# A change to a kernel

A Trainium2 kernel in raw Bass. Each change is traced through the code before it is run; then its result is given, and at the end why.

## The inputs

From the reference program:

~~~python
kernel_name = 'mk_conv_attn_hybrid_d2_conv_nhwc768_r4_7e7bc7'
~~~

The reference program's inputs, by name, type and shape:

~~~text
x: float32 [8, 32, 32, 192]
L0_conv_qkv_w: float32 [192, 576]
L0_conv_qkv_b: float32 [576]
L0_conv_proj_w: float32 [192, 192]
L0_conv_proj_b: float32 [192]
L0_conv_rel_pos_h: float32 [63, 16]
L0_conv_rel_pos_w: float32 [63, 16]
L1_attn_Wq: float32 [192, 192]
L1_attn_bq: float32 [192]
L1_attn_Wk: float32 [192, 192]
L1_attn_bk: float32 [192]
L1_attn_Wv: float32 [192, 192]
L1_attn_bv: float32 [192]
L1_ffn_W1: float32 [16, 192, 192]
L1_ffn_b1: float32 [16, 192]
L1_ffn_W2: float32 [16, 192, 192]
L1_ffn_b2: float32 [16, 192]
L1_ffn_Wg: float32 [16, 192]
L1_ffn_bg: float32 [16]
~~~

## The kernel

This version passes the check below. Parts that the changes do not touch are left out, as marked.

~~~python
from contextlib import ExitStack
import concourse.bass as bass
import numpy as np
from concourse import mybir
F32 = mybir.dt.float32
F16 = mybir.dt.float16
I32 = mybir.dt.int32
ALU = mybir.AluOpType
ACT = mybir.ActivationFunctionType
AX = mybir.AxisListType
P = 128
B, HI, WI, C = 8, 32, 32, 192
L = HI * WI
T = B * L
NH, HD = 12, 16
GH = 4
NG = NH // GH
STEPS = B * NG
CC = C // 2
KT = L // P
QH = L // 512
VW = 2 * HD
REL = HI + WI
PAIR = 2 * L
ROUNDS = T // PAIR
NCH = 3
GROUPS = 32
MAXSCALE = 64.0
E_N = 16
def make_identity(nc, pool, ident, done):
    nc.gpsimd.memset(ident[:, :], 0.0).then_inc(done, 1)
    pool.wait_ge(done, 1)
    nc.gpsimd.affine_select(out=ident[:, :], in_=ident[:, :], compare_op=ALU.not_equal, fill=1.0,
                            base=0, pattern=[[-1, P]], channel_multiplier=1).then_inc(done, 1)
def attention(nc, name, rel, scale, QK, RL, RLH, VN, OD, onehot_dram, head, early=None):
    QR = (3 if rel else 4) * HD
    R = QR + (2 * WI if rel else 0)
    RH = R + 1
    KR = RH + (8 if rel else 0)
    NA = 2 if rel else 1
    MR = 64
    BLK = QH * KT
    UNITS = GH * KT
    HALVES = 2 * UNITS
    PER_BLK = HALVES // BLK
    MAXBLK = BLK - 3
    EARLY = PER_BLK * (BLK - MAXBLK)
    ITERS = STEPS // 2
    with ExitStack() as ctx:
        def sb(n, shape, dt):
            return ctx.enter_context(nc.sbuf_tensor(f"{name}_{n}", shape, dt))
        def sem(n):
            return ctx.enter_context(nc.semaphore(f"{name}_{n}"))
# ... lines 54 to 61 left out
        KM = [head.KM, sb("kmax1", [P, 2, L], F16)]
        V = [sb(f"v{i}", [P, KT, GH, VW], F32) for i in range(2)]
        PT = sb("probs", [P, 2, GH, 512], F32)
        MX = [head.MX, sb("halfmax1", [P, UNITS, 2], F32)]
        MC, MT, ident = head.MC, head.MT, head.ident
        OT = sb("outT", [P, QH, 512], F32)
        RC = sb("recip", [P, 4 * GH, 1], F32)
        OS = sb("out", [P, QH, 4 * GH, HD], F32)
        psS = ctx.enter_context(nc.psum_tensor(f"{name}_psS", [P, 4, 512], F32))
        psR = ctx.enter_context(nc.psum_tensor(f"{name}_psR", [P, 3, 512], F32))
        psO = ctx.enter_context(nc.psum_tensor(f"{name}_psO", [P, 512], F32))
        const_done = sem("const_done")
        const_dma = sem("const_dma")
        const_km = [head.const_km, sem("const_km1")]
        loaded = [sem(f"loaded{i}") for i in range(2)]
        loadedm = [head.loadedm, sem("loadedm1")]
        relrow = [sem(f"relrow{c}") for c in range(2)]
        mrow = sem("mrow")
        scores = sem("scores")
        exped = sem("exped")
        pvdone = sem("pvdone")
        ring_full = sem("ring_full")
        ring_free = sem("ring_free")
        maxed = sem("maxed")
        otc = sem("otc")
        recips = sem("recips")
        paced = sem("paced")
        stored = [sem(f"stored{i}") for i in range(QH)]
        TERMS = ((0, 0), (0, 1), (1, 0)) if rel else ((0, 0), (0, 1), (1, 0), (1, 1))
        NLOAD = ((NA + 1) * 3 + NA * 3 + 2) if rel else 2 * 4 + 2
        NLOADM = 2 * (2 + 2 + 3) if rel else 2 * 2 * 4
        NROW = NA
        CONSTS = 16 * 2 * (11 if rel else 1)
        NREL = 6
        SCORES, PVS, HALFS = 2 * BLK, BLK, QH
        def jobs_of(u, first, last):
            after = [[] for _ in range(BLK + 1)]
            for blk in range(BLK):
                offset, j = (1, EARLY + PER_BLK * blk) if blk < MAXBLK else (2, PER_BLK * (blk - MAXBLK))
                if not (last and u + offset >= 2):
                    after[blk] += [("max", j + i, offset) for i in range(PER_BLK)]
            if not (last and u == 1):
                after[MAXBLK].insert(2, ("rows",))
            after[KT + 2].append(("back", 0, 0))
            if not (first and u == 0):
                after[2].append(("back", -1, 1))
            if last and u == 1:
                after[BLK].append(("back", 0, 1))
            return after
        FIRST = [("max", j, 0) for j in range(HALVES)] + [("rows",)] + [("max", j, 1) for j in range(EARLY)]
        PROLOGUE = len(FIRST)
        def number(first, last):
            at, out = 0, []
            for u in range(2):
                after = []
                for js in jobs_of(u, first, last):
                    after.append([(at + n, j) for n, j in enumerate(js)])
                    at += len(js)
                out.append(after)
            return out, at
        JOBS_FIRST, N_FIRST = number(True, False)
        JOBS, N_BODY = number(False, False)
        JOBS_LAST, _ = number(False, True)
        BASE0 = PROLOGUE
        BASE1 = PROLOGUE + N_FIRST
        def base_of(i):
            return BASE1 + (i - 1) * N_BODY
# ... lines 129 to 140 left out
        def max_of(j):
            r, half, p, qt = j % 2, j // 2 % 2, j // 4 % 2, j // 8
            return r, half, p, qt, r * 16 + p * 8 + qt
        block = ctx.enter_context(nc.Block())
# ... lines 145 to 163 left out
            def load_values(s, buf, part):
                x = slice(KT // 2 * part, KT // 2 * part + KT // 2)
                pool.dma_start(V[buf][:, x, :, :], VN[s][:, x, :, :]).then_inc(loaded[buf], 16)
# ... lines 167 to 207 left out
            def step(s, u, last):
                for blk in range(BLK):
                    pool.wait_ge(pvdone, s * PVS + blk + 2)
                    nc.gpsimd.sem_inc(paced, 1)
                    if not last:
                        load_maxima(s + 2, u, blk)
                    load(s + 1, 1 - u, blk)
# ... lines 215 to 220 left out
            def row_of_maxima(buf, free):
                sp.wait_ge(ring_free, free)
                for c in range(NA):
                    sp.dma_start(A[buf][c][R:R + 1, :, :].rearrange("o h (t q) -> o (h t) q", q=P), MT[:, :])\
                      .then_inc(mrow, 16)
# ... lines 226 to 231 left out
            def store(s, qh, base, n):
                sp.wait_ge(ring_free, base + n + 4)
                sp.dma_start(OD[s][:, 4 * qh:4 * qh + 4, :],
                             OS[:, qh, :, :].rearrange("p (t h) d -> p t (h d)", t=4)).then_inc(stored[qh], 16)
# ... lines 236 to 294 left out
        def _(pe):
            def job(jn, j, base, slot, free, buf, halves, rows):
                pe.wait_ge(ring_free, base + free)
                if j[0] == "max":
                    r, half, p, qt, _ = max_of(j[1])
                    b = (buf + j[2]) % 2
                    at = slice(64 * r, 64 * r + MR)
                    mm = nc.tensor.matmul(psR[:, slot, :], AM[b][half][at, p, P * qt:P * qt + P],
                                          KM[b][at, p, 512 * half:512 * half + 512], start=True, stop=True)
                elif j[0] == "rows":
                    pe.wait_ge(maxed, rows + 1)
                    mm = nc.tensor.transpose(psR[0:UNITS, slot, 0:P], MC[:, :], ident[:, :])
                else:
                    pe.wait_ge(otc, halves + QH * j[1] + j[2] + 2)
                    for qt in range(4):
                        mm = nc.tensor.transpose(psR[:, slot, P * qt:P * qt + P],
                                                 OT[:, j[2], P * qt:P * qt + P], ident[:, :])
                mm.then_inc(ring_full, 1)
            def scores_pair(buf, kt, qh, pair, n, pairs):
                pe.wait_ge(exped, pairs + n + 1)
                for j in range(2):
                    keys, queries = slice(P * kt, P * kt + P), slice(512 * qh, 512 * qh + 512)
                    h = 2 * pair + j
                    mm = nc.tensor.matmul(psS[:, (2 * n + j) % 4, :], K[buf][:, h, keys], A[buf][kt % NA][:, h, queries],
                                          start=True, stop=True)
                mm.then_inc(scores, 1)
            def pv(buf, blk, blks, halves):
                kt, qh = blk % KT, blk // KT
                pe.wait_ge(exped, 2 * (blks + blk + 1) + 2)
                if kt == 0:
                    pe.wait_ge(otc, halves + qh + 1)
                for h in range(GH):
                    mm = nc.tensor.matmul(psO[32 * h:32 * h + 32, :], V[buf][:, kt, h, :], PT[:, blk % 2, h, :],
                                          start=(kt == 0), stop=(kt == KT - 1))
                mm.then_inc(pvdone, 1)
            def step(i, u, jobs, base, first, last, slot, free):
                s = 2 * i + u
                blks, halves = s * BLK, s * QH
                pe.wait_ge(mrow, s * (16 * NROW) + 16 * NROW)
                pe.wait_ge(loaded[u], i * (16 * NLOAD) + 16 * NLOAD)
                for blk in range(BLK):
                    kt, qh = blk % KT, blk // KT
# ... lines 337 to 377 left out
        def _(act):
            head.wait_projected(act)
            nc.scalar.sem_inc(exped, 2)
            nc.scalar.sem_inc(otc, 1)
            def copy_out(s, qh, before):
                act.wait_ge(pvdone, s * PVS + KT * (qh + 1) + 2)
                if before is not None:
                    act.wait_ge(ring_free, before + 4)
                nc.scalar.copy(OT[:, qh, :], psO[:, :]).then_inc(otc, 1)
            def step(i, u, first, last, before):
                s = 2 * i + u
                for n in range(2 * BLK):
                    blk, pair = n // 2, n % 2
                    act.wait_ge(scores, s * SCORES + n + 1)
                    act.wait_ge(pvdone, s * PVS + blk + 1)
                    b0 = 2 * n % 4
                    nc.scalar.activation(PT[:, blk % 2, 2 * pair:2 * pair + 2, :], psS[:, b0:b0 + 2, :], ACT.Exp,
                                         scale=scale).then_inc(exped, 1)
                    if n == 1 and not (first and u == 0):
                        copy_out(s - 1, 1, before(u - 1, 1))
                    if n == 2 * KT + 1:
                        copy_out(s, 0, before(u, 0))
                if last and u == 1:
                    copy_out(s, 1, before(u, 1))
            def before_first(u, qh):
                if u == 0:
                    return None
                return BASE0 + back_number(JOBS_FIRST, 0, 0, 0) if qh == 0 else BASE0 + back_number(JOBS_FIRST, 1, -1, 1)
            def before_in(base, prior, prior_jobs, jobs):
                def f(u, qh):
                    if qh == 0:
                        return base + back_number(jobs, 0, 0, 0) if u == 1 else prior + back_number(prior_jobs, 1, 0, 0)
                    if u == -1:
                        return prior + back_number(prior_jobs, 1, -1, 1)
                    return base + back_number(jobs, u, -1, 1)
                return f
            for u in range(2):
                step(0, u, True, False, before_first)
            step_1 = before_in(base_of(1), BASE0, JOBS_FIRST, JOBS)
# ... lines 417 to 425 left out
        def _(dve):
            nc.vector.sem_inc(pvdone, 2)
            nc.vector.sem_inc(ring_free, 3)
            def job(jn, j, base, slot, buf, steps):
                dve.wait_ge(ring_full, base + jn + 1)
                if j[0] == "max":
                    r, half, p, qt, unit = max_of(j[1])
                    mx = MX[(buf + j[2]) % 2]
                    nc.vector.tensor_reduce(mx[:, unit, half:half + 1], psR[:, slot, :], AX.X, ALU.max)\
                        .then_inc(ring_free, 1)
                    if j[1] == HALVES - 1:
                        dve.wait_ge(ring_free, base + jn + 4)
                        nc.vector.tensor_tensor(MC[:, :], mx[:, :, 0], mx[:, :, 1], ALU.max).then_inc(maxed, 1)
                elif j[0] == "rows":
                    if steps is not None:
                        dve.wait_ge(mrow, steps * (16 * NROW) + 16 * NROW)
                    nc.vector.tensor_scalar(MT[:, :], psR[0:UNITS, slot, 0:P], -1.0 / MAXSCALE, None, ALU.mult)\
                        .then_inc(ring_free, 1)
                else:
                    qh, half = j[2], steps * QH + j[1] * QH + j[2]
                    o = psR[:, slot, :].rearrange("p (x v) -> p x v", v=VW)
                    dve.wait_ge(ring_free, base + jn + 3)
                    nc.vector.reciprocal(RC[:, :, :], o[:, :, HD:HD + 1]).then_inc(recips, 1)
                    dve.wait_ge(recips, half + 1)
                    dve.wait_ge(stored[qh], steps * 16 + (16 * j[1] + 16))
                    nc.vector.tensor_tensor(OS[:, qh, :, :], o[:, :, 0:HD], RC[:, :, :].to_broadcast([P, 4 * GH, HD]),
                                            ALU.mult).then_inc(ring_free, 1)
            for n, j in enumerate(FIRST):
                job(n, j, 0, first_slot(n), 0, None)
            def step(i, u, jobs, base, slot):
                for js in jobs[u]:
                    for jn, j in js:
                        job(jn, j, base, slot(jn), u, 2 * i + u)
            for u in range(2):
                step(0, u, JOBS_FIRST, BASE0, lambda n: first_slot(BASE0 + n))
            with dve.Fori(1, ITERS - 1) as i:
                for u in range(2):
# ... lines 463 to 468 stand in the diff
    RX = 8
    EPS = 1e-5
    with ExitStack() as ctx:
        def sb(n, shape, dt=F32):
            return ctx.enter_context(nc.sbuf_tensor(f"{name}_{n}", shape, dt))
        def ps(n, shape):
            return ctx.enter_context(nc.psum_tensor(f"{name}_{n}", shape, F32))
        def sem(n):
            return ctx.enter_context(nc.semaphore(f"{name}_{n}"))
        def stored():
            return [sb(f"half{i}", [P, NCH, PAIR], F16) for i in range(2)], sb("v", [P, NT, NH, VW])
        if not first:
            HL, VT = stored()
            X = sb("x", [P, NT, C])
        XN = sb("xnT", [CC, 2, PAIR])
        QF = sb("qk", [P, NCH, PAIR])
        if first:
            X = sb("xT", [CC, 2, PAIR])
        else:
            O = sb("attn", [P, NT, C])
            XM = sb("xm", [P, NT, C])
        WQK = sb("wqk", [CC, 2, 2 * C])
        WV = sb("wv", [CC, 2, C])
        BV2 = sb("bv", [P, 2 * C])
        if first:
            RT = sb("relT", [P, 2, 2 * HI - 1, GH])
            RTS = [sb(f"relThalf{i}", [P, 2, 2 * HI - 1, GH], F16) for i in range(2)]
# ... lines 496 to 498 left out
        SC = sb("sc", [P, NCH])
        psQ = ps("psQ", [P, 2, 512])
        psV = ps("psV", [P, 2, 512])
        psR = ps("psR", [P, 4, 512])
        PROJ = [psV[:, 0, :], psV[:, 1, :], psR[:, 0, :], psR[:, 1, :]]
# ... lines 504 to 517 left out
        if first:
# ... lines 519 to 525 left out
            HALF = sb("half", [CC, 4])
# ... lines 527 to 531 left out
            XS = range(0, HI, RX)
            BANKS = ([(g, hw, x0, 64 * g) for hw in range(2) for x0 in XS for g in range(2)] +
# ... lines 534 to 542 left out
        else:
            OTs = sb("attnT", [CC, 2, 2, P])
            WP = sb("wproj", [CC, 2, C])
# ... lines 546 to 549 left out
            HALF = sb("half", [P, NT])
            RS = sb("rstd", [P, NT])
            ident = sb("ident", [P, P])
# ... lines 553 to 596 left out
        block = ctx.enter_context(nc.Block())
        @block.sync
        def _(sp):
# ... lines 600 to 608 left out
            if first:
                sp.dma_start(G[:, :], CONST["group"]).then_inc(wload, 16)
                sp.wait_ge(preset, 3)
                for r in range(2):
                    for h in range(GH):
                        for hw in range(2):
                            row = 64 * r + HD * h
# ... lines 616 to 854 left out
        def _(dve):
# ... lines 856 to 921 left out
            def low_half(j, m, tokens=slice(0, PAIR)):
                dve.wait_ge(hi, j * NCH + m + 1)
                dve.wait_ge(qkst, j * 192 + 16)
                half = nc.vector.scalar_tensor_tensor(HL[1][:, m, tokens], QF[:, m, tokens], SC[:, m:m + 1],
# ... lines 926 to 982 left out
CM = C + 2
EMPTY = 1 << 20
def route(nc, name, early, ON, WG, BG, X3, SLOTS, TR, IXA):
    NT = PAIR // P
    EPS = 1e-5
    with ExitStack() as ctx:
        def sb(n, shape, dt=F32):
            return ctx.enter_context(nc.sbuf_tensor(f"{name}_{n}", shape, dt))
        def ps(n, shape):
            return ctx.enter_context(nc.psum_tensor(f"{name}_{n}", shape, F32))
        def sem(n):
            return ctx.enter_context(nc.semaphore(f"{name}_{n}"))
        XR = early.X
        Os = [early.O, sb("attn", [P, 2, NG, KT, GH * HD])]
        XT = sb("xT", [CC, 2, PAIR])
# ... lines 998 to 1000 left out
        HALF = sb("half", [P, NT, 1])
# ... lines 1002 to 1013 left out
        PW = sb("place", [P, NT, E_N])
# ... lines 1015 to 1018 left out
        TRI = sb("before", [P, P])
        ONE = sb("ones", [P, P])
        ident = sb("ident", [P, P])
# ... lines 1022 to 1060 left out
        NM = 4
# ... lines 1062 to 1064 left out
        block = ctx.enter_context(nc.Block())
# ... lines 1066 to 1176 left out
        def _(act):
            for r in range(ROUNDS):
                for n in range(NT // 2):
                    act.wait_ge(xtp, r * (NT // 2) + (n + 1))
                    for t in range(2):
                        a = nc.scalar.copy(XT[:, :, P * (2 * n + t):P * (2 * n + t + 1)],
                                           psT[0:CC, n % 4, 2 * P * t:2 * P * t + 2 * P]
                                           .rearrange("p (c t) -> p c t", c=2))
                    a.then_inc(xts, 1)
        @block.vector
        def _(dve):
# ... lines 1188 to 1190 left out
            def normalise(r):
                X, at = XR[:, tiles(r), :], r * NM
                dve.wait_ge(oload[r % 2], r // 2 * 96 + 96)
                for b in range(2):
                    x = X[:, KT * b:KT * b + KT, 0:C].rearrange("p t (g c) -> p t g c", g=NG)
                    ins = nc.vector.tensor_tensor(x, x, Os[r % 2][:, b].rearrange("p g t c -> p t g c"), ALU.add)
# ... lines 1197 to 1258 left out
            def step(at, ins):
                ins.then_inc(fin, 1)
                dve.wait_ge(fin, at)
# ... lines 1262 to 1283 left out
def experts(nc, name, X3, W, wl, WDONE, TLs, IXA, OUT):
# ... lines 1285 to 1288 left out
    with ExitStack() as ctx:
        def sb(n, shape, dt=F32):
            return ctx.enter_context(nc.sbuf_tensor(f"{name}_{n}", shape, dt))
        def ps(n, shape):
            return ctx.enter_context(nc.psum_tensor(f"{name}_{n}", shape, F32))
        def sem(n):
            return ctx.enter_context(nc.semaphore(f"{name}_{n}"))
# ... lines 1296 to 1298 left out
        XM = sb("xm", [P, 2, C])
        XT = sb("xmT", [CC + 1, 2, 2, P])
# ... lines 1301 to 1303 left out
        ident = sb("ident", [P, P])
# ... lines 1305 to 1312 left out
        free = sem("free")
# ... lines 1314 to 1323 left out
        block = ctx.enter_context(nc.Block())
        @block.gpsimd
        def _(pool):
# ... lines 1327 to 1340 left out
            for i in range(1):
# ... lines 1342 to 1357 left out
                nc.gpsimd.sem_inc(gate, 1)
        @block.tensor
        def _(pe):
            pe.wait_ge(made, 5)
            pe.wait_ge(wl, WDONE)
            def turn(dst, src, done):
                for c in range(2):
                    mm = nc.tensor.transpose(dst[0:CC, P * c:P * c + P], src[:, CC * c:CC * c + CC], ident[:, :])
                mm.then_inc(done, 1)
            def layer(dst, xT, w, e, done):
                for c in range(2):
                    k = CC + c
                    mm = nc.tensor.matmul(dst[:, 0:C], xT[0:k, c, :], w[0:k, c, bass.ds(e, 1), :]
                                          .rearrange("p o n -> p (o n)"), start=(c == 0), stop=(c == 1))
                mm.then_inc(done, 1)
# ... lines 1373 to 1397 left out
        def _(act):
            nc.scalar.sem_inc(xts, 2)
            nc.scalar.sem_inc(hs, 2)
            nc.scalar.sem_inc(hts, 2)
            act.wait_ge(made, 5)
            def to_sbuf(dst, src, done):
                nc.scalar.copy(dst[0:CC], src[0:CC, 0:2 * P].rearrange("p (c t) -> p c t", c=2)).then_inc(done, 1)
# ... lines 1405 to 1417 left out
                        act.wait_ge(htp, n + (m + 1))
                        act.wait_ge(yp, n + (m + 1))
                        to_sbuf(HT[:, m % 2], psG[:, m % 2, :], hts)
        @block.vector
        def _(dve):
            nc.vector.sem_inc(xtp, 2)
            nc.vector.sem_inc(hp, 2)
            nc.vector.sem_inc(yp, 2)
            nc.vector.sem_inc(ys, 2)
            for i in range(1):
                n = i * UN
                for k in range(UN + 4):
                    if k < UN:
                        q, p = k % NB, k % 2
                        dve.wait_ge(got[q], i * (16 * UN // NB) + 16 * (k // NB + 1))
                        dve.wait_ge(xtp, n + (k + 1))
                        nc.vector.tensor_scalar(XM[:, p, :], XG[:, q, 0:C], XG[:, q, C:C + 1], XG[:, q, C + 1:CM],
                                                ALU.subtract, ALU.mult).then_inc(xm, 1)
                    if k >= 4:
                        m = k - 4
                        dve.wait_ge(yp, n + (m + 1 + 2))
                        dve.wait_ge(free, n + (m + 1))
                        nc.vector.tensor_tensor(Y[:, m % NB, :], psY[:, m % 2, 0:C], XG[:, m % NB, 0:C], ALU.add)\
                            .then_inc(ys, 1)
class Head:
    def __init__(self, nc, ctx, name, rel, QK, RL, RLH, onehot):
        def sb(n, shape, dt):
            return ctx.enter_context(nc.sbuf_tensor(f"{name}_{n}", shape, dt))
# ... lines 1446 to 1459 stand in the diff
        self.LAST = 96 + (192 if rel else 0)
    def wait_projected(self, engine):
        engine.wait_ge(self.qkst, ROUNDS * 192 + 16)
# ... lines 1463 to 1484 stand in the diff
            for half in range(2):
                cols = slice(512 * half, 512 * half + 512)
                pool.dma_start(KM[at + WI:64 * r + 64, :, cols], every(onehot[16 * half:16 * half + 16, cols], 2))\
                    .then_inc(self.const_km, 16)
        pool.wait_ge(self.xst, 384 + 16)
        for r in range(2):
            at = 64 * r
            pool.dma_start(KM[at:at + HD, :, :], pair(0, 1, r)).then_inc(self.loadedm, 16)
            for half in range(2):
                am = self.AM[half]
                pool.dma_start(am[at:at + HD, :, :], pair(0, 0, r)).then_inc(self.loadedm, 16)
                pool.dma_start(am[at + HD:at + HD + WI, :, :],
                               self.RL[0, 0].rearrange("(k r p) t -> r k p t", p=2, r=2)[r]).then_inc(self.loadedm, 16)
                pool.dma_start(am[at + HD + WI:at + 64, :, :],
                               self.RLH[0].rearrange("x i (k r p) t -> i r x k (p t)", p=2, r=2)
                               [0, r, 4 * half:4 * half + 4]).then_inc(self.loadedm, 16)
class Early:
    per = 6
    XDONE = 16 * (STEPS // 2 - 1)
    WDONE = 16 * 6
    def __init__(self, nc, ctx, X2, weights):
        self.X = ctx.enter_context(nc.sbuf_tensor("f_x", [P, T // P, CM], F32))
        self.W = [ctx.enter_context(nc.sbuf_tensor(f"f_w{i}", [CC + 1, 2, E_N, C], F32)) for i in (1, 2)]
        self.O = ctx.enter_context(nc.sbuf_tensor("f_attn", [P, 2, NG, KT, GH * HD], F32))
        self.xl = ctx.enter_context(nc.semaphore("f_xl"))
        self.ol = ctx.enter_context(nc.semaphore("f_ol"))
        self.wl = ctx.enter_context(nc.semaphore("f_wl"))
        self.X2, self.given = X2, weights
    def tokens(self, sp, t0, n):
        sp.dma_start(self.X[:, bass.ds(t0, n), 0:C],
                     self.X2[bass.ds(t0 * P, n * P), :].rearrange("(t p) c -> p t c", p=P)).then_inc(self.xl, 16)
    def attn(self, sp, OD, n):
        sp.dma_start(self.O[:, n // NG, n % NG, :, :], OD[n]).then_inc(self.ol, 16)
    def weights(self, sp, i, part):
        w, (wt, bias) = self.W[i], self.given[i]
        if part < 2:
            sp.dma_start(w[0:CC, part], wt.rearrange("(c p) e n -> c p e n", p=CC)[part]).then_inc(self.wl, 16)
        else:
            sp.dma_start(w[CC:CC + 1, 1], bias.rearrange("(o e) n -> o e n", o=1)).then_inc(self.wl, 16)
def hybrid_block(nc, a, out):
    def dram(n, shape, dt=F32):
        return nc.dram_tensor(n, shape, dt, kind=DRAM_KIND).ap()
    QK1 = dram("qk1", (STEPS, 2, 2, GH * HD, L), F16)
    RL1 = dram("rel1", (STEPS, 2, P, L), F16)
    RLH1 = dram("relh1", (STEPS, KT, 2, 4 * GH, L), F16)
    VN1 = dram("v1", (STEPS, P, KT, GH, VW))
    O1 = dram("attn1", (STEPS, P, KT, GH * HD))
    X2 = dram("x2", (T, C))
    QK2 = dram("qk2", (STEPS, 2, 2, GH * HD, L), F16)
    VN2 = dram("v2", (STEPS, P, KT, GH, VW))
    O2 = dram("attn2", (STEPS, P, KT, GH * HD))
    X3 = dram("x3", (T, CM))
    SLOTS = dram("slots", (LIST, 1), I32)
    const = {"group": a["group"], "sc": a["sc1"]}
    with ExitStack() as ctx:
        head = Head(nc, ctx, "h1", True, QK1, RL1, RLH1, a["onehot"])
        project(nc, "p1", True, a["xT"], {"wqk": a["c_wqk"], "bqk": a["c_bqk"], "wv": a["c_wv"], "bv": a["c_bv"],
                                          "relT": a["relT"]}, const, QK1, VN1, head, RL=RL1, RLH=RLH1)
        attention(nc, "a1", True, 1.0, QK1, RL1, RLH1, VN1, O1, a["onehot"], head)
    const = {"group": a["group"], "sc": a["sc2"]}
    with ExitStack() as ctx:
        head = Head(nc, ctx, "h2", False, QK2, None, None, a["onehot"])
        project(nc, "p2", False, a["x"], {"wqk": a["a_wqk"], "bqk": a["a_bqk"], "wv": a["a_wv"], "bv": a["a_bv"],
                                          "proj_w": a["proj_w"], "proj_b": a["proj_b"]}, const, QK2, VN2, head,
                ON=O1, X2=X2)
# ... lines 1550 to 1556 stand in the diff
def constants():
    t = np.arange(L)
    onehot = np.zeros((REL + 2, L), np.float16)
    onehot[t // WI, t] = 1
    onehot[HI + t % WI, t] = 1
    onehot[REL] = MAXSCALE
    c = np.arange(CC)
    n = C // GROUPS
    group = ((c[:, None] // n == c[None, :] // n) / n).astype(np.float32)
    rows = np.arange(NCH)[None, :] * P + np.arange(P)[:, None]
    sc1 = np.where(rows < C, 1.0, HD ** -0.5).astype(np.float32)
    return {"onehot": onehot, "group": group, "sc1": sc1, "sc2": np.ones((P, NCH), np.float32)}
def kernel(**inputs):
    import concourse.bacc as _bacc
    from concourse.bass_utils import run_bass_kernel_spmd as _run
    i = {k: np.asarray(v) for k, v in inputs.items()}
    x = i["x"].reshape(T, C)
    qkv_w, qkv_b = i["L0_conv_qkv_w"], i["L0_conv_qkv_b"]
    given = {
        "x": x, "xT": x.T,
        "c_wqk": qkv_w[:, :2 * C], "c_bqk": qkv_b[:2 * C], "c_wv": qkv_w[:, 2 * C:], "c_bv": qkv_b[2 * C:],
        "relT": np.stack([i["L0_conv_rel_pos_h"][::-1].T, i["L0_conv_rel_pos_w"][::-1].T]),
        "proj_w": i["L0_conv_proj_w"], "proj_b": i["L0_conv_proj_b"],
        "a_wqk": np.concatenate([i["L1_attn_Wq"], i["L1_attn_Wk"]], 1),
        "a_bqk": np.concatenate([i["L1_attn_bq"], i["L1_attn_bk"]]),
        "a_wv": i["L1_attn_Wv"], "a_bv": i["L1_attn_bv"],
        "wg": i["L1_ffn_Wg"].T, "bg": i["L1_ffn_bg"],
        "w1": i["L1_ffn_W1"].transpose(2, 0, 1), "b1": i["L1_ffn_b1"],
# ... lines 1585 to 1597 left out
~~~

## The check

Each version is built for the chip and then run in the instruction-level simulator with its race detector on. The run must end, and the outputs must be finite and agree with the reference within bounds. A version can fail by a data race, a semaphore race, a deadlock, NaN or inf, wrong values, a read of memory that it has not written, or a refusal by the build. The simulator fills memory that was never written with NaN and refuses most reads of bytes that still belong to an earlier tile.

## Change 1, to the kernel above

~~~diff
--- before.py
+++ after.py
@@ -463,6 +463,369 @@
                     step(i, u, JOBS, base_of(i), slot_of)
             for u in range(2):
                 step(ITERS - 1, u, JOBS_LAST, base_of(ITERS - 1), slot_of)
+def attention_pairs(nc, name, scale, QK, VN, OD, onehot_dram, head, early):
+    TERMS = ((0, 0), (0, 1), (1, 0))
+    R = len(TERMS) * HD
+    PAIRS = GH // 2
+    BLK = QH * KT
+    UNITS = GH * KT
+    HALF = PAIRS * 2 * KT // QH
+    PER_BLK = QH * HALF // BLK
+    NEXT = 5
+    AHEAD = NEXT + HALF // PER_BLK
+    EARLY = PER_BLK * (BLK - AHEAD)
+    RING = 2
+    BANKS = 3
+    ITERS = STEPS // 2
+    with ExitStack() as ctx:
+        def sb(n, shape, dt):
+            return ctx.enter_context(nc.sbuf_tensor(f"{name}_{n}", shape, dt))
+        def sem(n):
+            return ctx.enter_context(nc.semaphore(f"{name}_{n}"))
+        A = [head.A, sb("qrows1", [P, PAIRS, L], F16)]
+        K = [head.K, sb("krows1", [P, PAIRS, L], F16)]
+        V = [sb(f"v{i}", [P, KT, GH, VW], F32) for i in range(2)]
+        PT = sb("probs", [P, 2, GH, 512], F32)
+        MX = sb("halfmax", [P, UNITS, 2], F32)
+        MC = sb("rowmax", [P, UNITS], F32)
+        MT = sb("rowmaxT", [GH, QH, 512], F16)
+        ident = sb("ident", [P, P], F32)
+        OT = sb("outT", [P, QH, 512], F32)
+        RC = sb("recip", [P, 4 * GH, 1], F32)
+        OS = sb("out", [P, QH, 4 * GH, HD], F32)
+        psR = ctx.enter_context(nc.psum_tensor(f"{name}_psR", [P, RING, 1024], F32))
+        psS = ctx.enter_context(nc.psum_tensor(f"{name}_psS", [P, BANKS, 512], F32))
+        psO = ctx.enter_context(nc.psum_tensor(f"{name}_psO", [P, 512], F32))
+        const_done = sem("const_done")
+        const_dma = sem("const_dma")
+        loaded = [head.loaded, sem("loaded1")]
+        loadedv = [sem(f"loadedv{i}") for i in range(2)]
+        mrow = sem("mrow")
+        scores = sem("scores")
+        exped = sem("exped")
+        pvdone = sem("pvdone")
+        ring_full = sem("ring_full")
+        ring_free = sem("ring_free")
+        maxed = sem("maxed")
+        otc = sem("otc")
+        recips = sem("recips")
+        paced = sem("paced")
+        stored = [sem(f"stored{i}") for i in range(QH)]
+        NLOAD = 16 * 2 * 2 * len(TERMS)
+        NROW = 16 * 2
+        SCORES, PVS = GH * BLK + QH, BLK
+        assert SCORES % BANKS == 0
+        def jobs_of(u, first, last):
+            end = last and u == 1
+            out = [[] for _ in range(BLK + 1)]
+            for blk in range(BLK):
+                if blk < NEXT:
+                    offset, j = 0, HALF + EARLY + PER_BLK * blk
+                elif blk < AHEAD:
+                    offset, j = 1, PER_BLK * (blk - NEXT)
+                else:
+                    offset, j = 1, HALF + PER_BLK * (blk - AHEAD)
+                if not (end and offset):
+                    out[blk] += [("max", j + i, offset) for i in range(PER_BLK)]
+            if not (first and u == 0):
+                out[2].append(("back", -1, 1))
+            out[KT + 2].append(("back", 0, 0))
+            if end:
+                out[BLK].append(("back", 0, 1))
+            return out
+        PROLOGUE = HALF + EARLY
+        def number(first, last):
+            at, out = 0, []
+            for u in range(2):
+                step = []
+                for jobs in jobs_of(u, first, last):
+                    step.append([(at + n, j) for n, j in enumerate(jobs)])
+                    at += len(jobs)
+                out.append(step)
+            return out, at
+        JOBS_FIRST, N_FIRST = number(True, False)
+        JOBS, N_BODY = number(False, False)
+        JOBS_LAST, _ = number(False, True)
+        BASE0 = PROLOGUE
+        BASE1 = PROLOGUE + N_FIRST
+        assert N_BODY % RING == 0
+        def base_of(i):
+            return BASE1 + (i - 1) * N_BODY
+        def number_of(jobs, u, job):
+            return next(n for a in jobs[u] for n, j in a if j == job)
+        def max_of(j):
+            qh, t, pair, kh = j // HALF, j % HALF // (2 * PAIRS), j // 2 % PAIRS, j % 2
+            return qh, t, pair, kh, GH * (qh * (KT // QH) + t) + pair
+        def place(blk, o):
+            return GH * blk + o + sum(blk > b for b in (NEXT, AHEAD))
+        def bank(m):
+            return (m + 1) % BANKS
+        block = ctx.enter_context(nc.Block())
+        @block.gpsimd
+        def _(pool):
+            def load_values(s, buf, part):
+                x = slice(KT // 2 * part, KT // 2 * part + KT // 2)
+                pool.dma_start(V[buf][:, x, :, :], VN[s][:, x, :, :]).then_inc(loadedv[buf], 16)
+            make_identity(nc, pool, ident, const_done)
+            head.load_step(pool, 1, A[1], K[1], loaded[1])
+            head.wait_projected(pool)
+            for part in range(2):
+                load_values(0, 0, part)
+            def step(s, u, first):
+                for blk in range(BLK):
+                    if blk == 0 and not first:
+                        pool.wait_ge(scores, s * SCORES + 1)
+                        nc.gpsimd.sem_inc(paced, 1)
+                        head.load_step(pool, s + 1, A[1 - u], K[1 - u], loaded[1 - u])
+                    if blk in (6, 8):
+                        pool.wait_ge(pvdone, s * PVS + blk + 2)
+                        nc.gpsimd.sem_inc(paced, 1)
+                        load_values(s + 1, 1 - u, blk // 2 - 3)
+            step(0, 0, True)
+            step(1, 1, False)
+            with pool.Fori(1, ITERS - 1) as i:
+                for u in range(2):
+                    step(2 * i + u, u, False)
+            step(STEPS - 2, 0, False)
+        @block.sync
+        def _(sp):
+            def row_of_maxima(buf, qh, unit):
+                sp.wait_ge(exped, unit + 1)
+                for r in range(2):
+                    row = 64 * r + R
+                    sp.dma_start(A[buf][row:row + 1, :, 512 * qh:512 * qh + 512], MT[PAIRS * r:PAIRS * r + PAIRS, qh, :])\
+                      .then_inc(mrow, 16)
+            def store(s, qh, base, n):
+                sp.wait_ge(ring_free, base + n + RING + 1)
+                sp.dma_start(OD[s][:, 4 * qh:4 * qh + 4, :],
+                             OS[:, qh, :, :].rearrange("p (t h) d -> p t (h d)", t=4)).then_inc(stored[qh], 16)
+            for qh in range(QH):
+                nc.sync.sem_inc(stored[qh], 16)
+            for i in range(2):
+                for r in range(2):
+                    row = 64 * r + R
+                    sp.dma_start(K[i][row:row + 1, :, :], onehot_dram[REL:REL + 1, :].rearrange("k (o t) -> k o t", o=1)
+                                 .to_broadcast([1, PAIRS, L])).then_inc(const_dma, 16)
+            head.wait_projected(sp)
+            row_of_maxima(0, 0, 0)
+            def step(i, u, jobs, base, first, last):
+                s = 2 * i + u
+                more = not (last and u == 1)
+                if u == 0 and not first:
+                    early.tokens(sp, (i - 1) * early.per, ROUNDS * PAIR // P - (ITERS - 2) * early.per if last else early.per)
+                for blk in range(BLK):
+                    if blk == NEXT + 1:
+                        row_of_maxima(u, 1, s * SCORES + place(NEXT, GH) + 1)
+                    if blk == AHEAD + 1 and more:
+                        row_of_maxima(1 - u, 0, s * SCORES + place(AHEAD, GH) + 1)
+                    if first and blk % 5 == 3:
+                        sp.wait_ge(pvdone, s * PVS + blk + 2)
+                        early.weights(sp, u, blk // 5)
+                    if last and u == 0 and blk == 6:
+                        for qh in range(QH):
+                            sp.wait_ge(stored[qh], 16 + 16 * 2 * NG)
+                    if last and u == 0 and blk in range(6, 12):
+                        sp.wait_ge(pvdone, s * PVS + blk + 2)
+                        early.attn(sp, OD, blk - 6)
+                    if blk == 4 and not (first and u == 0):
+                        store(s - 1, 1, base, number_of(jobs, u, ("back", -1, 1)))
+                    if blk == KT + 4:
+                        store(s, 0, base, number_of(jobs, u, ("back", 0, 0)))
+                if not more:
+                    store(s, 1, base, number_of(jobs, u, ("back", 0, 1)))
+            for u in range(2):
+                step(0, u, JOBS_FIRST, BASE0, True, False)
+            with sp.Fori(1, ITERS - 1) as i:
+                for u in range(2):
+                    step(i, u, JOBS, base_of(i), False, False)
+            for u in range(2):
+                step(ITERS - 1, u, JOBS_LAST, base_of(ITERS - 1), False, True)
+            for qh in range(QH):
+                sp.wait_ge(stored[qh], 16 * STEPS + 16)
+        @block.tensor
+        def _(pe):
+            def job(n, j, base, slot, buf, halves):
+                pe.wait_ge(ring_free, base + n + 1)
+                if j[0] == "max":
+                    qh, t, pair, kh, _ = max_of(j[1])
+                    b, q = (buf + j[2]) % 2, 512 * qh + P * t
+                    for r in range(2):
+                        of = slice(64 * r, 64 * r + R)
+                        mm = nc.tensor.matmul(psR[:, slot, 512 * r:512 * r + 512], A[b][of, pair, q:q + P],
+                                              K[b][of, pair, 512 * kh:512 * kh + 512], start=True, stop=True)
+                else:
+                    pe.wait_ge(otc, halves + QH * j[1] + j[2] + 2)
+                    for qt in range(4):
+                        mm = nc.tensor.transpose(psR[:, slot, P * qt:P * qt + P],
+                                                 OT[:, j[2], P * qt:P * qt + P], ident[:, :])
+                mm.then_inc(ring_full, 1)
+            def two_scores(s, buf, kt, qh, pair, m, first):
+                if not (first and m == 0):
+                    pe.wait_ge(exped, s * SCORES + m)
+                keys, queries = slice(P * kt, P * kt + P), slice(512 * qh, 512 * qh + 512)
+                for r in range(2):
+                    of = slice(64 * r, 64 * r + R + 1)
+                    nc.tensor.matmul(psS[:, bank(m + r), :], K[buf][of, pair, keys], A[buf][of, pair, queries],
+                                     start=True, stop=True).then_inc(scores, 1)
+            def row(half, m, combined, free):
+                pe.wait_ge(maxed, combined)
+                if free is not None:
+                    pe.wait_ge(exped, free)
+                for t in range(KT // QH):
+                    at = GH * (half * (KT // QH) + t)
+                    mm = nc.tensor.transpose(psS[0:GH, bank(m), P * t:P * t + P], MC[:, at:at + GH], ident[:, :])
+                mm.then_inc(scores, 1)
+            def pv(s, buf, i, blk):
+                kt, qh, halves = blk % KT, blk // KT, s * QH
+                pe.wait_ge(exped, s * SCORES + place(blk, GH - 1) + 2)
+                if blk == 0:
+                    pe.wait_ge(loadedv[buf], i * 32 + 32)
+                if kt == 0:
+                    pe.wait_ge(otc, halves + qh + 1)
+                for h in range(GH):
+                    mm = nc.tensor.matmul(psO[32 * h:32 * h + 32, :], V[buf][:, kt, h, :],
+                                          PT[:, blk % 2, 2 * (h % 2) + h // 2, :],
+                                          start=(kt == 0), stop=(kt == KT - 1))
+                mm.then_inc(pvdone, 1)
+            def step(i, u, jobs, base, first, last, shift):
+                s = 2 * i + u
+                end, start = last and u == 1, first and u == 0
+                pe.wait_ge(mrow, s * (QH * NROW) + NROW)
+                for blk in range(BLK):
+                    kt, qh = blk % KT, blk // KT
+                    if blk == NEXT and not end:
+                        pe.wait_ge(loaded[1 - u], i * NLOAD + (1 + u) * NLOAD)
+                    if blk == KT:
+                        pe.wait_ge(mrow, s * (QH * NROW) + QH * NROW)
+                    for pair in range(PAIRS):
+                        two_scores(s, u, kt, qh, pair, place(blk, 2 * pair), start)
+                        for n, j in jobs[u][blk][:1] if pair == 0 else jobs[u][blk][1:]:
+                            job(n, j, base, (n + shift) % RING, u, s * QH)
+                    if blk == NEXT:
+                        m = place(blk, GH)
+                        row(1, m, 2 * s + 2, s * SCORES + (m + 2 - BANKS))
+                    if blk == AHEAD and not end:
+                        m = place(blk, GH)
+                        row(0, m, 2 * s + 3, s * SCORES + (m + 2 - BANKS))
+                    if blk >= 1:
+                        pv(s, u, i, blk - 1)
+                    elif not start:
+                        pv(s - 1, 1 - u, i + u - 1, BLK - 1)
+                if end:
+                    pv(s, u, i, BLK - 1)
+                    for n, j in jobs[u][BLK]:
+                        job(n, j, base, (n + shift) % RING, u, s * QH)
+            pe.wait_ge(const_done, 2)
+            pe.wait_ge(loaded[0], NLOAD)
+            for n in range(PROLOGUE):
+                job(n, ("max", n, 0), 0, n % RING, 0, 0)
+                if n == HALF + 1:
+                    row(0, -1, 1, None)
+            pe.wait_ge(const_dma, 16 * 4)
+            for u in range(2):
+                step(0, u, JOBS_FIRST, BASE0, True, False, BASE0)
+            with pe.Fori(1, ITERS - 1) as i:
+                for u in range(2):
+                    step(i, u, JOBS, base_of(i), False, False, BASE1)
+            for u in range(2):
+                step(ITERS - 1, u, JOBS_LAST, base_of(ITERS - 1), False, True, BASE1)
+        @block.scalar
+        def _(act):
+            head.wait_projected(act)
+            nc.scalar.sem_inc(otc, 1)
+            def copy_out(s, qh, before):
+                act.wait_ge(pvdone, s * PVS + KT * (qh + 1) + 2)
+                if before is not None:
+                    act.wait_ge(ring_free, before + RING + 1)
+                nc.scalar.copy(OT[:, qh, :], psO[:, :]).then_inc(otc, 1)
+            def row(half, s, m, done):
+                act.wait_ge(scores, s * SCORES + m + 2)
+                if done is not None:
+                    act.wait_ge(mrow, done)
+                nc.scalar.activation(MT[:, half, :], psS[0:GH, bank(m), :], ACT.Copy, scale=-1.0 / MAXSCALE).then_inc(exped, 1)
+            def step(i, u, first, last, before):
+                s = 2 * i + u
+                end = last and u == 1
+                for blk in range(BLK):
+                    for o in range(GH):
+                        m = place(blk, o)
+                        act.wait_ge(scores, s * SCORES + m + 2)
+                        if o == 0:
+                            act.wait_ge(pvdone, s * PVS + blk + 1)
+                        nc.scalar.activation(PT[:, blk % 2, o, :], psS[:, bank(m), :], ACT.Exp, scale=scale)\
+                            .then_inc(exped, 1)
+                    if blk == NEXT:
+                        row(1, s, place(blk, GH), s * (QH * NROW) + NROW)
+                    if blk == AHEAD and not end:
+                        row(0, s, place(blk, GH), s * (QH * NROW) + 2 * NROW)
+                    if blk == 0 and not (first and u == 0):
+                        copy_out(s - 1, 1, before(u - 1, 1))
+                    if blk == KT:
+                        copy_out(s, 0, before(u, 0))
+                if end:
+                    copy_out(s, 1, before(u, 1))
+            def before_first(u, qh):
+                if u == 0:
+                    return None
+                return BASE0 + (number_of(JOBS_FIRST, 0, ("back", 0, 0)) if qh == 0 else
+                                number_of(JOBS_FIRST, 1, ("back", -1, 1)))
+            def before_in(base, prior, prior_jobs, jobs):
+                def f(u, qh):
+                    if qh == 0:
+                        return (base + number_of(jobs, 0, ("back", 0, 0)) if u == 1 else
+                                prior + number_of(prior_jobs, 1, ("back", 0, 0)))
+                    if u == -1:
+                        return prior + number_of(prior_jobs, 1, ("back", -1, 1))
+                    return base + number_of(jobs, u, ("back", -1, 1))
+                return f
+            row(0, 0, -1, None)
+            for u in range(2):
+                step(0, u, True, False, before_first)
+            step_1 = before_in(base_of(1), BASE0, JOBS_FIRST, JOBS)
+            for u in range(2):
+                step(1, u, False, False, step_1)
+            with act.Fori(2, ITERS - 1) as i:
+                for u in range(2):
+                    step(i, u, False, False, before_in(base_of(i), base_of(i - 1), JOBS, JOBS))
+            for u in range(2):
+                step(ITERS - 1, u, False, True,
+                     before_in(base_of(ITERS - 1), base_of(ITERS - 2), JOBS, JOBS_LAST))
+        @block.vector
+        def _(dve):
+            nc.vector.sem_inc(pvdone, 2)
+            nc.vector.sem_inc(ring_free, RING)
+            def job(n, j, base, slot, s):
+                dve.wait_ge(ring_full, base + n + 1)
+                if j[0] == "max":
+                    qh, _, _, kh, unit = max_of(j[1])
+                    nc.vector.tensor_reduce(MX[:, unit:unit + GH - 1:PAIRS, kh], psR[:, slot, :].rearrange("p (r k) -> p r k", r=2),
+                                            AX.X, ALU.max).then_inc(ring_free, 1)
+                    if j[1] % HALF == HALF - 1:
+                        dve.wait_ge(ring_free, base + n + RING + 1)
+                        of = slice(UNITS // QH * qh, UNITS // QH * qh + UNITS // QH)
+                        nc.vector.tensor_tensor(MC[:, of], MX[:, of, 0], MX[:, of, 1], ALU.max).then_inc(maxed, 1)
+                else:
+                    qh, half = j[2], s * QH + j[1] * QH + j[2]
+                    o = psR[:, slot, 0:512].rearrange("p (x v) -> p x v", v=VW)
+                    dve.wait_ge(ring_free, base + n + RING)
+                    nc.vector.reciprocal(RC[:, :, :], o[:, :, HD:HD + 1]).then_inc(recips, 1)
+                    dve.wait_ge(recips, half + 1)
+                    dve.wait_ge(stored[qh], s * 16 + (16 * j[1] + 16))
+                    nc.vector.tensor_tensor(OS[:, qh, :, :], o[:, :, 0:HD], RC[:, :, :].to_broadcast([P, 4 * GH, HD]),
+                                            ALU.mult).then_inc(ring_free, 1)
+            for n in range(PROLOGUE):
+                job(n, ("max", n, 0), 0, n % RING, None)
+            def step(i, u, jobs, base, shift):
+                for blk in jobs[u]:
+                    for n, j in blk:
+                        job(n, j, base, (n + shift) % RING, 2 * i + u)
+            for u in range(2):
+                step(0, u, JOBS_FIRST, BASE0, BASE0)
+            with dve.Fori(1, ITERS - 1) as i:
+                for u in range(2):
+                    step(i, u, JOBS, base_of(i), BASE1)
+            for u in range(2):
+                step(ITERS - 1, u, JOBS_LAST, base_of(ITERS - 1), BASE1)
 def project(nc, name, first, IN, W, CONST, QK, VN, head, RL=None, RLH=None, ON=None, X2=None):
     NT = PAIR // P
     assert NCH == 3
@@ -1446,14 +1809,19 @@
         def sem(n):
             return ctx.enter_context(nc.semaphore(f"{name}_{n}"))
         self.rel, self.QK, self.RL, self.RLH, self.onehot = rel, QK, RL, RLH, onehot
-        self.AM = [sb(f"qmax0_{h}", [P, 2, L], F16) for h in range(2)] if rel else [sb("qmax0", [P, 2, L], F16)] * 2
-        self.KM = sb("kmax0", [P, 2, L], F16)
-        self.MX = sb("halfmax0", [P, GH * KT, 2], F32)
-        self.MC = sb("rowmax", [P, GH * KT], F32)
-        self.MT = sb("rowmaxT", [GH * KT, P], F16)
-        self.ident = sb("ident", [P, P], F32)
-        self.loadedm = sem("loadedm0")
-        self.const_km = sem("const_km0")
+        if rel:
+            self.AM = [sb(f"qmax0_{h}", [P, 2, L], F16) for h in range(2)]
+            self.KM = sb("kmax0", [P, 2, L], F16)
+            self.MX = sb("halfmax0", [P, GH * KT, 2], F32)
+            self.MC = sb("rowmax", [P, GH * KT], F32)
+            self.MT = sb("rowmaxT", [GH * KT, P], F16)
+            self.ident = sb("ident", [P, P], F32)
+            self.loadedm = sem("loadedm0")
+            self.const_km = sem("const_km0")
+        else:
+            self.A = sb("qrows0", [P, 2, L], F16)
+            self.K = sb("krows0", [P, 2, L], F16)
+            self.loaded = sem("loaded0")
         self.qkst, self.vst, self.xst = sem("qkst"), sem("vst"), sem("xst")
         self.last = sem("last")
         self.XST = ROUNDS * 384 - 192 + 16 if rel else ROUNDS * 64 + 16
@@ -1463,22 +1831,24 @@
         engine.wait_ge(self.vst, (ROUNDS - 1) * 96 + 16)
         engine.wait_ge(self.xst, self.XST)
         engine.wait_ge(self.last, self.LAST)
+    def load_step(self, pool, s, A, K, done):
+        for n, (a, k) in enumerate(((0, 0), (0, 1), (1, 0))):
+            for r in range(2):
+                of = slice(64 * r + HD * n, 64 * r + HD * n + HD)
+                pool.dma_start(A[of, :, :], self.QK[s, a, 0].rearrange("(r p d) t -> r d p t", p=2, r=2)[r]).then_inc(done, 16)
+                pool.dma_start(K[of, :, :], self.QK[s, k, 1].rearrange("(r p d) t -> r d p t", p=2, r=2)[r]).then_inc(done, 16)
     def load(self, pool):
         def pair(part, kind, r):
             return self.QK[0, part, kind].rearrange("(r p d) t -> r d p t", p=2, r=2)[r]
         def every(rows, n):
             k, t = rows.shape
             return rows.rearrange("k (o t) -> k o t", o=1).to_broadcast([k, n, t])
-        KM, onehot = self.KM, self.onehot
         pool.wait_ge(self.qkst, 192 + 16)
         pool.wait_ge(self.vst, 96 + 16)
         if not self.rel:
-            for n, (a, k) in enumerate(((0, 0), (0, 1), (1, 0), (1, 1))):
-                for r in range(2):
-                    of = slice(64 * r + HD * n, 64 * r + HD * n + HD)
-                    pool.dma_start(self.AM[0][of, :, :], pair(a, 0, r)).then_inc(self.loadedm, 16)
-                    pool.dma_start(KM[of, :, :], pair(k, 1, r)).then_inc(self.loadedm, 16)
+            self.load_step(pool, 0, self.A, self.K, self.loaded)
             return
+        KM, onehot = self.KM, self.onehot
         for r in range(2):
             at = 64 * r + HD
             pool.dma_start(KM[at:at + WI, :, :], every(onehot[HI:REL, :], 2)).then_inc(self.const_km, 16)
@@ -1550,7 +1920,7 @@
         early = Early(nc, ctx, X2, ((a["w1"], a["b1"]), (a["w2"], a["b2"])))
         TR = ctx.enter_context(nc.sbuf_tensor("f_tileExpert", [1, P], I32))
         IXA = ctx.enter_context(nc.sbuf_tensor("f_slotsAll", [P, NTILE], I32))
-        attention(nc, "a2", False, 1.0 / float(np.sqrt(C)), QK2, None, None, VN2, O2, a["onehot"], head, early)
+        attention_pairs(nc, "a2", 1.0 / float(np.sqrt(C)), QK2, VN2, O2, a["onehot"], head, early)
         route(nc, "r", early, O2, a["wg"], a["bg"], X3, SLOTS, TR, IXA)
         experts(nc, "e", X3, early.W, early.wl, early.WDONE, TR, IXA, out)
 DRAM_KIND = "Internal"
~~~

### Trace

1. The diff, hunk by hunk.
 - Hunk 1 adds `attention_pairs`: SBUF `qrows1/krows1`, `v0/1`, `probs`, `halfmax`, `rowmax`, `rowmaxT [4,2,512]`, `ident`, `outT`, `recip`, `out`; PSUM `psR [P,2,1024]`, `psS [P,3,512]`, `psO`; semaphores `const_done`, `const_dma`, `loaded`, `loadedv`, `mrow`, `scores`, `exped`, `pvdone`, `ring_*`, `maxed`, `otc`, `recips`, `paced`, `stored`; five engine programs.
 - Hunk 2 makes `Head` allocate `qrows0`, `krows0`, `loaded0` when `rel` is false, the old buffers otherwise.
 - Hunk 3 adds `load_step` and uses it in `load`.
 - Hunk 4 calls `attention_pairs` for the second attention.

2. Constants: GH=4, KT=8, QH=2, PAIRS=2, BLK=16, UNITS=32. HALF=2·2·8/2=16, PER_BLK=32/16=2, NEXT=5, AHEAD=5+8=13, EARLY=2·3=6, PROLOGUE=22. STEPS=24, ITERS=12. SCORES=64+2=66, divisible by 3. Jobs: blocks 0–4 take j=22..31 at offset 0, blocks 5–12 take j=0..15 at offset 1, blocks 13–15 take j=16..21 at offset 1. All 32 are covered. N_BODY=2·(32+2)=68, even. N_FIRST=67, BASE0=22, BASE1=89.

3. PSUM: psR 2·1024·4 = 8 KiB, 4 banks; psS 3 banks; psO 1. The total is 8 of 8. The projection's `psQ`, `psV`, `psR` sit in their own ExitStack, which has left before. A max matmul writes `512 * r:512 * r + 512`, one bank. The reduce reads `[P,2,512]` over two banks into `MX[:, unit:unit+3:2, kh]`, two elements; shapes agree.

4. Row tiles: r=0 uses partitions 0–47, r=1 64–111, so two row groups may run together. Do they share a bank? In max they go to separate banks of the slot; in `two_scores` to `bank(m)` and `bank(m+1)`, distinct. Successive pairs: m=0 uses banks 1,2 and m=2 uses 0,1. The second waits `exped >= s*66+2`. For bank(m+1), m=2: score 3 lies in bank 1, last held by score 0. Exped counts the prologue row as 1, so exped s·66+k+2 means score k is done; the value 2 means score 0 is done. Score 2 reuses the bank of item −1, earlier still. This is exact. The tensor engine completes matmuls in program order by the Trainium skill (TensorE: Matmul & The Clock Gate).

5. Rows in the rotation: `place(5,4)` = 20+4+0 = 24; block 6 starts at place 25. Row m=24 waits exped ≥ s·66+23, which means item 21 is done; 24 and 21 share a bank. At block 13: place(13,4)=52+4+1=57, waits 56, item 54, same bank. `place(14,0)`=56+2=58. The last item is place(15,3)=65. Next step's m=0 waits exped ≥ (s+1)·66, item 64 done; item 66+1 shares with 64. Good. For the first step m=0 is skipped: banks 1 and 2 are unused, row −1 took bank 0. On end, row 57 is skipped but `place` still adds 1: block 14 starts at 58 while only 57 items precede. Would `scores` then lag by one on the last step, with act waiting `scores >= s*66+60`?

6. Test of that at AHEAD=13, s=23. `place(14,0)=56+sum(14>b)=58`, independent of end. Before block 14 the scores count is: 1 (row −1) + 23·66 + block items 0..13 (56) + row 5 (1) = s·66+58. Block 14's pair 0 adds two, reaching s·66+60. Act waits for item 58: s·66+60. The count met is exactly 60, but normally it would be 61 after the second. Item 58 at o=0 requires 60, reached after both matmuls. PE waits first: two_scores m=58 needs exped ≥ s·66+58. Exped before: 1+s·66+56+1 = s·66+58 after block 13. Met, once item 56 is finished, so stricter rather than blocked. Act o=0 runs, exped 59. Act o=1, m=59, waits scores ≥ s·66+61. PE has issued only 60; the next pair m=60 waits exped ≥ s·66+60, while exped stands at 59.

7. Can anything between release this? On PE after pair 0 comes `jobs[u][14][:1]`; on end, block 14 has no offset-1 jobs, so none. Then pair 1 `two_scores(... place(14,2)=60)` waits exped ≥ s·66+60. Nothing else increments `scores` or `exped`: the printed increments are the matmuls, `row` on PE, the exps, and `row` on act. Recheck the offset against an ordinary step: scores before block 14 there is 1+s·66+56+2 = s·66+59; item 58 raises it to 60 and item 59 to 61, both within the pair. On end the pair stops at 60. So act waits for 61 with PE waiting for exped 60.

8. Does the initial count hold? PE's prologue calls `row(0, -1, 1, None)` with `then_inc(scores, 1)` once. Act has `row(0, 0, -1, None)`, `scores >= 1`, exped 1. No other seeds: act seeds `otc` only, vector seeds `pvdone` and `ring_free`, sp seeds `stored`. The per-step total in ordinary steps: 16 blocks·4 + two rows = 66. So entry to s=23 is 23·66+1=1519 on both. PE after block 13: 1519+56+1=1576; block 14 pair 0: 1578. Act item 59 waits 23·66+61=1579. Exped there: 1576+1=1577; PE's next wait is 23·66+60=1578. Both stand one short.

9. `sum(blk > b for b in (NEXT, AHEAD))` has no `end` argument, and `place` is the only source of m in PE and act. The row guards are `if blk == AHEAD and not end` in both engines. Sp's own wait at `blk == AHEAD + 1 and more` is skipped too. The stall is certain for u=1 of `step(ITERS - 1, ...)`, provided earlier steps run.

10. Earlier hazards. `mrow`: each row of maxima raises 32; PE at s waits s·64+32, and at block 8 s·64+64, both reachable. MT half 1 is rewritten after mrow ≥ s·64+32; its prior DMA at s−1 ended at (s−1)·64+64, below that. Half 0 waits s·64+64, whose row-1 DMA comes earlier on sp.
 `row_of_maxima(u,1, s·66+place(5,4)+1)` waits exped ≥ s·66+26: item 24 done. Right.
 `maxed`: job j=15 raises odd values, j=31 even; `row(1)` waits 2s+2 at block 5, with j=31 issued in block 4. `row(0)` waits 2s+3, j=15 in block 12. Fine.
 `load_step` overwrites A[1−u] once scores ≥ s·66+1: every score of s−1 is finished by PE. At s=1 `scores` ≥ 67 covers step 0's 66 items plus the row −1.
 K's row 48 is written once by sp and A's by maxima; loads touch rows 0–47 only.

11. Slots: first steps use (n+22)%2 with n local, loop uses (n+89)%2 with N_BODY even; consistent. `ring_free` seeds 2, job n waits base+n+1: job n−2 freed. Adequate.

12. Ranking: no certain earlier failure appears; the early steps' counts close. The last step's numbering counts a row that the end does not make, and PE and act block on each other: `scores` at 1578 against 1579, `exped` at 1577 against 1578. The expected result is a deadlock in step 23, block 14.

Verdict before the run: it deadlocks (chance of passing: 4 in 100).

### Result

The version deadlocked.

~~~text
DeadlockException: Deadlock detected!
simulate(): machine quiescent with 43 timeline(s) still parked — deadlock:
  core 0 I-10253: parked on SemWait { wait: SyncWait { sync_type: semaphore, id: 187, ant_name: Some("a2_ring_free"), wait_mode: sem_ge_imm, wait_value: Some(818), wait_reg: None }, receive_overhead_ns: 0 }
  core 0 I-12426: parked on SemWait { wait: SyncWait { sync_type: semaphore, id: 184, ant_name: Some("a2_exped"), wait_mode: sem_ge_imm, wait_value: Some(1578), wait_reg: None }, receive_overhead_ns: 29 }
  core 0 I-14073: parked on SemWait { wait: SyncWait { sync_type: semaphore, id: 183, ant_name: Some("a2_scores"), wait_mode: sem_ge_imm, wait_value: Some(1579), wait_reg: None }, receive_overhead_ns: 8 }
[cut]
~~~

## Trying a fix

Steps 6 to 9 found this fault. `a2_exped` 1578 is the wait of `two_scores` for item 60, and `a2_scores` 1579 is act's wait for item 59. `a2_ring_free` 818 is sp's last store downstream. Both engines' numbering must omit the absent row.

~~~diff
--- before.py
+++ after.py
@@ -557,6 +557,6 @@
             qh, t, pair, kh = j // HALF, j % HALF // (2 * PAIRS), j // 2 % PAIRS, j % 2
             return qh, t, pair, kh, GH * (qh * (KT // QH) + t) + pair
-        def place(blk, o):
-            return GH * blk + o + sum(blk > b for b in (NEXT, AHEAD))
+        def place(blk, o, end=False):
+            return GH * blk + o + sum(blk > b for b in ((NEXT,) if end else (NEXT, AHEAD)))
         def bank(m):
             return (m + 1) % BANKS
@@ -676,7 +676,7 @@
                     mm = nc.tensor.transpose(psS[0:GH, bank(m), P * t:P * t + P], MC[:, at:at + GH], ident[:, :])
                 mm.then_inc(scores, 1)
-            def pv(s, buf, i, blk):
+            def pv(s, buf, i, blk, end=False):
                 kt, qh, halves = blk % KT, blk // KT, s * QH
-                pe.wait_ge(exped, s * SCORES + place(blk, GH - 1) + 2)
+                pe.wait_ge(exped, s * SCORES + place(blk, GH - 1, end) + 2)
                 if blk == 0:
                     pe.wait_ge(loadedv[buf], i * 32 + 32)
@@ -699,5 +699,5 @@
                         pe.wait_ge(mrow, s * (QH * NROW) + QH * NROW)
                     for pair in range(PAIRS):
-                        two_scores(s, u, kt, qh, pair, place(blk, 2 * pair), start)
+                        two_scores(s, u, kt, qh, pair, place(blk, 2 * pair, end), start)
                         for n, j in jobs[u][blk][:1] if pair == 0 else jobs[u][blk][1:]:
                             job(n, j, base, (n + shift) % RING, u, s * QH)
@@ -709,9 +709,9 @@
                         row(0, m, 2 * s + 3, s * SCORES + (m + 2 - BANKS))
                     if blk >= 1:
-                        pv(s, u, i, blk - 1)
+                        pv(s, u, i, blk - 1, end)
                     elif not start:
                         pv(s - 1, 1 - u, i + u - 1, BLK - 1)
                 if end:
-                    pv(s, u, i, BLK - 1)
+                    pv(s, u, i, BLK - 1, end)
                     for n, j in jobs[u][BLK]:
                         job(n, j, base, (n + shift) % RING, u, s * QH)
@@ -749,5 +749,5 @@
                 for blk in range(BLK):
                     for o in range(GH):
-                        m = place(blk, o)
+                        m = place(blk, o, end)
                         act.wait_ge(scores, s * SCORES + m + 2)
                         if o == 0:
~~~

Block 14 of the end step now starts at item 57. Its first pair brings `scores` to 1577 and then 1578, which act's waits for items 57 and 58 need. Banks stay in rotation: item 57 follows 54, item 58 follows 55. The final `pv` waits for 1584, and `exped` ends there. The risk is a fault in the final copy-out or the later stages, which the deadlock kept from running. Chance of passing: 88 in 100.

The patched version passed the check.

The run confirms that the stall is gone and that no fault showed in the final copy-out or the later stages; the patched version was not run on a chip. The patch cures the fault. Both engines number the end step by the items they issue, and nothing of the change is given up. Instead, both engines could issue an unused row at block 13 of that step, at the price of needless work. The tensor engine's wait for `maxed` at `2 * s + 3` would then have to be left out there, because no job of that step raises `maxed` to 49.

## Why change 1 failed

The rule that decides the case is that wait values taken from a numbering must count only increments that are really issued; it comes from the code. Before the change the second attention ran through `attention`. There `number` counted only the jobs that `jobs_of` really lists, so the row left out at the end took no number, and `scores` counted only pairs of scores, none of which is skipped. A chip would hang too: the waits are unsatisfiable by the code, a cause of hangs that the Trainium skill (Debugging Trainium Hangs) lists.

The trace in hindsight. The trace's forecast was right, by the right cause, and steps 6 to 8 decided it.

Three side statements are false. Step 4, "r=0 uses partitions 0–47, r=1 64–111", fails for scores, whose slice `64 * r + R + 1` takes 0–48 and 64–112. Step 9, "`place` is the only source of m in PE and act": the prologue rows pass −1 directly. Step 10, "loads touch rows 0–47 only": with r = 1 they also write 64–111, and the extra rows are 48 and 112. None changes the verdict. The patched version's pass settles, within this check, the doubts about banks, `mrow`, `maxed` and slots.

To carry over. When a shared numbering function feeds semaphore waits and some items are skipped on the first or last step, recount the numbering on that step against the increments really issued, on both engines.
